# A change to a kernel

A Trainium2 kernel in raw Bass. Each change is traced through the code before it is run; then its result is given, and at the end why.

## The inputs

From the reference program:

~~~python
kernel_name = 'mk_gps_d2_gnn_r64_6ef481'
~~~

The reference program's inputs, by name, type and shape:

~~~text
x: float32 [128, 512]
src: int32 [2048]
dst: int32 [2048]
edge_weight: float32 [2048]
L0_gnn_W_gcn: float32 [2, 512, 512]
L0_gnn_b_gcn: float32 [2, 512]
L0_gnn_W_mlp: float32 [2, 512, 512]
L0_gnn_b_mlp: float32 [2, 512]
L0_mix_Wq: float32 [512, 512]
L0_mix_Wkv: float32 [1024, 512]
L0_ffn_Wg: float32 [512, 8]
L0_ffn_W1: float32 [8, 512, 1024]
L0_ffn_b1: float32 [8, 1024]
L0_ffn_W2: float32 [8, 1024, 512]
L0_ffn_b2: float32 [8, 512]
L1_gnn_W: float32 [512, 512]
L1_gnn_b: float32 [512]
L1_gnn_diffusion_weights: float32 [4]
L1_mix_W_qkv: float32 [512, 1536]
L1_mix_W_out: float32 [512, 512]
L1_mix_b_out: float32 [512]
L1_ffn_gate_w: float32 [512, 16]
L1_ffn_routing_bias: float32 [16]
L1_ffn_w1: float32 [16, 512, 1365]
L1_ffn_w2: float32 [16, 512, 1365]
L1_ffn_w3: float32 [16, 1365, 512]
L1_ffn_sw1: float32 [512, 1365]
L1_ffn_sw2: float32 [512, 1365]
L1_ffn_sw3: float32 [1365, 512]
~~~

## The kernel

This version passes the check below. Parts that the changes do not touch are left out, as marked.

~~~python
import numpy as np
import concourse.bass as bass
from concourse import mybir
ALU = mybir.AluOpType
ACT = mybir.ActivationFunctionType
AX_X = mybir.AxisListType.X
F32 = mybir.dt.float32
F32R = mybir.dt.float32r
I32 = mybir.dt.int32
P = 128
D = 512
KT = D // P
EDGES = 2048
ET = EDGES // P
EQ = 4
HEADS = 8
DH = D // HEADS
PAIRS = HEADS // 2
PW = 2 * (DH + 1)
E0 = 8
F0 = 1024
TOP0 = max(P * 2 // E0, 1)
EG = P // TOP0
GROUPS = E0 // EG
# ... lines 25 to 28 left out
NE = E1 + 1
CHUNK = [(0, 512), (512, 512), (1024, F1 - 1024)]
NC = len(CHUNK)
FT = -(-F1 // P)
JOIN = 3
JOINED = NE // JOIN * JOIN - (NE % JOIN == 0) * JOIN
assert NE - JOINED == 2
ALONE = JOIN
CARRY = [F1 * j // P * P for j in range(1, JOIN)]
CARRY = [0] + [F1 * j - c for j, c in zip(range(1, JOIN), CARRY)] + [0]
TILES = [(F1 + CARRY[j]) // P for j in range(JOIN - 1)] + [-(-(F1 + CARRY[JOIN - 1]) // P), FT]
LAST_ROWS = [P] * (JOIN - 1) + [F1 + CARRY[JOIN - 1] - (TILES[JOIN - 1] - 1) * P, F1 - (FT - 1) * P]
H_COLS = max(FT * P, F1 + max(CARRY))
DOWN = [[(0, 3), (3, 3), (6, 3), (9, n - 9)] for n in TILES]
HT_CHUNK = [[(0, 4), (4, 4), (8, n - 8)] for n in TILES]
W3_UNITS = len(DOWN[0])
UNITS = 2 * KT + W3_UNITS
SLOTS = 5
EARLY = 2
SMALL = (3 * ET, 2 * KT, 4, KT * E0, KT * E1, E1)
SETS = 2 * GROUPS * CHUNKS0
PAIRS_N = 6
SLOT = 3 * D
LN_EPS = 1e-5
ATT_EPS = 1e-6
LEAK = 0.01
TINY = 1e-37
LAST_EXPERTS = [slice(0, EG // 2), slice(EG // 2, EG)]
HALF = [slice(0, D // 2), slice(D // 2, D)]
HALF_T = [slice(0, KT // 2), slice(KT // 2, KT)]
def even(n):
    return n + n % 2
def up32(n):
    return -(-n // 32) * 32
def gps_kernel(nc, x, small_in, gcn_w, mlp_w, mlp_b, wq0, wk0, wv0, w1_0, b1_0, w2_0, b2_0,
               gnn_w, gnn_b, wq1, wk1, wv1, wout, bout, w1, w2, sw1, sw2, w3, out):
    base = up32(nc.sbuf_base)
    size_set = KT * EG * D * 4
    at_d = base + SLOTS * size_set + 32
    size_w = KT * D * 4
    size_pair = 2 * SLOT * 4
    def slot_at(i):
        return base + size_set * i
    def place(name, shape, dt, at):
        return nc.alloc_sbuf_tensor_at(name, shape, dt, offset=at)
    class Cursor:
        def __init__(self, at):
            self.at = at
        def __call__(self, name, shape, dt=F32):
            t = place(name, shape, dt, self.at)
            self.at += up32(int(np.prod(shape[1:])) * 4)
            return t
# ... lines 81 to 96 left out
    wk1_sb = c("wk1_sb", [P, KT, D])
# ... lines 98 to 117 left out
    x3 = x0
    xn = d("xn", [P, D])
    xnT = d("xnT", [P, KT, P])
    at_xT = d.at
    xT_hi = d("xT_hi", [P, KT, P], F32R)
    xT_lo = d("xT_lo", [P, KT, P], F32R)
# ... lines 124 to 127 left out
    ident = d("ident", [P, P])
# ... lines 129 to 138 left out
    def part(i):
        return small_sb[:, sum(SMALL[:i]):sum(SMALL[:i + 1])]
# ... lines 141 to 160 left out
    sums_first, x1_sum, unit_sum, mean2 = sums[:, 0:2], sums[:, 0:1], sums[:, 2:5], sums[:, 5:6]
    x1_total, minus_mean3, x3_squares = sums[:, 1:2], sums[:, 6:7], sums[:, 7:8]
# ... lines 163 to 204 left out
    ps = nc.alloc_psum_tensor("ps", [P, 8, 512], F32)
    def bank(i):
        return ps[:, i, :]
    def tiles(i):
        return ps[:, i, :].rearrange("p (t n) -> p t n", t=KT)
    def row_of(i):
        return ps[:, i:i + NC, :].rearrange("p b n -> p (b n)")[:, 0:F1]
    def half_tiles(i, b):
        return ps[:, i + b, HALF[0]].rearrange("p (t n) -> p t n", t=KT // 2)
    def half_bank(i):
        return ps[:, i, HALF[0]]
    x2_ps = [half_bank(4), half_bank(7)]
    unit_1_ps = [half_bank(2), half_bank(3)]
    wout_halves = [ps[:, 2, 0:1 + D // 2], half_bank(6)]
    x_halves = [ps[:, i, HALF[0]].rearrange("p (t n) -> p t n", t=KT // 2) for i in (0, 6)]
    mix_halves = [ps[:, i, HALF[0]].rearrange("p (t n) -> p t n", t=KT // 2) for i in (0, 7)]
    mean2_ps = ps[:, 5, 0:2]
    GATE = slice(even(F1), even(F1) + E1)
    gate1_out = ps[:, 2, even(F1) - 2 * D:even(F1) - 2 * D + E1]
    def both_halves(i):
        return ps[:, i:i + 2, HALF[0]].rearrange("p b (t n) -> p b t n", t=KT // 2)
    last_halves = [half_bank(7), half_bank(0)]
    def poly_bank(k):
        return bank(6 - k % 2)[:, 3 * P:4 * P]
    def sem(name):
        return nc.alloc_semaphore(name)
    ld_x, ld_small, ld_rows = sem("ld_x"), sem("ld_small"), sem("ld_rows")
# ... lines 232 to 244 left out
    xn_ready, xnT_ps, xnT_ready = sem("xn_ready"), sem("xnT_ps"), sem("xnT_ready")
# ... lines 246 to 248 left out
    q_ps, k_ps, v_ps = sem("q_ps"), sem("k_ps"), sem("v_ps")
# ... lines 250 to 267 left out
    x_hi_ready, x_lo_ready = sem("x_hi_ready"), sem("x_lo_ready")
# ... lines 269 to 273 left out
    N_CONSTS = 7
    RANK_STEPS = 4
    def row(v):
        return v.rearrange("(a n) -> a n", a=1)
    def set_no(g, r, w):
        return 2 * CHUNKS0 * g + CHUNKS0 * w + r
    def loads_of(n):
        return 16 * (n // SLOTS + 1)
    def used_of(n, t):
        return KT * n + t + 1
    def kind_of(e):
        return e % JOIN if e < JOINED else ALONE
    def unit_w1(e, k):
        return k if isinstance(e, int) and e == 0 else UNITS * e - KT + k
    def unit_w2(e, k):
        if isinstance(e, int) and e == 0:
            return unit_w1(0, KT + k)
        if isinstance(e, int) and e == NE - 1:
            return unit_w1(e, KT + 1 + k)
        return UNITS * e - KT + 2 * KT + k
    def unit_w3(e, u):
        if isinstance(e, int) and e == NE - 2:
            return unit_w1(NE - 1, KT if u == 0 else 2 * KT + u)
        if isinstance(e, int) and e == NE - 1:
            return unit_w1(e, 3 * KT + u)
        return UNITS * e + UNITS + u
    def pair_of_w1(e, k):
        return (k if isinstance(e, int) and e == 0 else k - KT) % PAIRS_N
    def pair_of_w2(e, k):
        if isinstance(e, int) and e in (0, NE - 1):
            return pair_of_w1(e, unit_w2(e, k) - unit_w1(e, 0))
        return (k + KT) % PAIRS_N
    def pair_of_w3(e, u):
        if isinstance(e, int) and e >= NE - 2:
            return pair_of_w1(NE - 1, unit_w3(e, u) - unit_w1(NE - 1, 0))
        return u % PAIRS_N
    block = nc.Block()
    with block as blk:
# ... lines 312 to 321 left out
            def load_set(g, r, w, t):
                slot = set_no(g, r, w) % SLOTS
                source = (w1_0, w2_0)[w]
                if set_no(g, r, w) == SETS - 1 and t == KT - 1:
                    for own, landed in zip(LAST_EXPERTS, (ld_set[slot][t], ld_last_experts)):
                        sp.dma_start(w_set[slot][:, t, own], source[g, r, :, t, own]).then_inc(landed, 16)
                    return
                sp.dma_start(w_set[slot][:, t], source[g, r, :, t]).then_inc(ld_set[slot][t], 16)
# ... lines 330 to 355 left out
            def load_up(raw, landed, w, k):
                sp.dma_start(raw[k][:], w[P * k:P * k + P, :]).then_inc(landed[k], 16)
# ... lines 358 to 365 left out
            def load_down(e, u, kind):
                t0, n = DOWN[kind][u]
                w = w3[bass.ds(e, 1)].rearrange("a p t n -> (a p) t n")
                sp.dma_start(w3_raw[u][:, 0:n], w[:, t0:t0 + n]).then_inc(ld_down[u], 16)
            def one(w, i):
                return w[bass.ds(i, 1)].rearrange("a r n -> (a r) n")
            def next_w1(e):
                for k in range(KT):
                    sp.wait_ge(lo_ready, unit_w1(e - 1, k) + 1)
                    load_up(w1_raw, ld_up[0], one(w1, e - 1), k)
            def next_w2(e):
                for k in range(KT):
                    sp.wait_ge(lo_ready, unit_w2(e - 1, k) + 1)
                    load_up(w2_raw, ld_up[1], one(w2, e - 1), k)
            def next_w3(e, kind):
                for u in range(W3_UNITS):
                    sp.wait_ge(lo_ready, unit_w3(e - 1, u) + 1)
                    load_down(e, u, kind)
# ... lines 384 to 415 left out
        def _(pool):
            pg = nc.gpsimd
            n = [0]
            def then(ins):
                n[0] += 1
                ins.then_inc(pool_seq, 1)
                pool.wait_ge(pool_seq, n[0])
# ... lines 423 to 438 left out
            def rsqrt_var(l):
                pool.wait_ge(var_ready, l + 1)
                pg.tensor_tensor(rstd[:], var_eps[:], neg_half[:], ALU.pow).then_inc(rstd_ready, 1)
# ... lines 442 to 447 left out
            def clear_pads(pairs):
                for i in pairs:
                    pg.memset(s_hi[i][:, F1:even(F1)].bitcast(F32), 0.0).then_inc(pads, 1)
                    pg.memset(s_lo[i][:, F1:even(F1)].bitcast(F32), 0.0).then_inc(pads, 1)
# ... lines 452 to 454 left out
            for k in range(KT):
                hi, lo = s_hi[pair_of_w1(0, k)][:, GATE], s_lo[pair_of_w1(0, k)][:, GATE]
                pg.tensor_copy(hi, gate1_w[:, k]).then_inc(gate_parts, 1)
                pool.wait_ge(gate_parts, 2 * k + 1)
                pg.tensor_tensor(lo, gate1_w[:, k], hi.bitcast(F32), ALU.subtract).then_inc(gate_parts, 1)
            pool.wait_ge(q_ps, 2)
            clear_pads(range(4, 5))
# ... lines 462 to 465 left out
        def _(act):
# ... lines 467 to 472 left out
            def copy_xnT(l, i):
                act.wait_ge(xnT_ps, l + 1)
                a.copy(xnT[:], tiles(i)).then_inc(xnT_ready, 1)
            def exp_q(l):
                act.wait_ge(negq_ready, l + 1)
                a.activation(neg_q[:], neg_q[:], ACT.Exp).then_inc(expq_ready, 1)
            def exp_k(l):
                act.wait_ge(negk_ready, l + 1)
                a.activation(neg_k[:], neg_k[:], ACT.Exp).then_inc(expk_ready, 1)
            def copy_v(l):
                act.wait_ge(v_ps, l + 1)
                v_in = bank(4).rearrange("p (h v) -> p h v", h=HEADS)
                if l == 0:
                    a.copy(v_aug[:, :, 0:DH], v_in).then_inc(v_ready, 1)
                else:
                    act.wait_ge(rstd_ready, 3)
                    a.activation(v_aug[:, :, 0:DH], v_in, ACT.Copy, scale=rstd[:]).then_inc(v_ready, 1)
            def copy_ah(i):
                act.wait_ge(ah_ps, i + 1)
                a.copy(ahT[:], tiles(1)).then_inc(ah_ready, 1)
            def leaked(layer):
                act.wait_ge(mlp_ps, layer + 1)
                a.mul(leak[:], bank(0), LEAK).then_inc(leak_ready, 1)
            copy_xnT(0, 0)
            act.wait_ge(y_ps, 1)
            a.copy(y[:], bank(1)).then_inc(y_ready, 1)
            exp_k(0)
            exp_q(0)
# ... lines 501 to 504 left out
            copy_xnT(1, 0)
            act.wait_ge(xn_ready, 2)
            act.dma_start(gnn_b_row[:], row(gnn_b)).then_inc(ld_gnn_b, 16)
            act.wait_ge(max0_ready, 1)
# ... lines 509 to 511 left out
                for r in range(CHUNKS0):
                    act.wait_ge(ffn_used, used_of(set_no(g, r, 0), KT - 1))
                    if CHUNKS0 * g + r > 0:
                        act.wait_ge(midT_ps, CHUNKS0 * g + r)
                    a.activation(mid[:], bank(3 + CHUNKS0 * g + r), ACT.Gelu).then_inc(mid_ready, 1)
                if g == 0:
                    act.wait_ge(ffn_used, used_of(set_no(g, 1, 1), KT - 1))
                    a.activation(unit_out[:], bank(2), ACT.Copy, accum_out=unit_sum[:, 0:1]).then_inc(unit_ready, 1)
            for b in range(2):
                act.wait_ge(unit_ps, b + 1)
                a.activation(unit_out[:, HALF[b]], unit_1_ps[b], ACT.Copy,
                             accum_out=unit_sum[:, 1 + b:2 + b]).then_inc(unit_ready, 1)
            for b in range(2):
                act.wait_ge(xnT_ps, 3 + b)
                a.copy(xnT[:, HALF_T[b]], x_halves[b]).then_inc(xnT_ready, 1)
            act.wait_ge(var_ready, 3)
            for b in range(2):
                a.copy(x2[:, HALF[b]], x2_ps[b]).then_inc(x2_ready, 1)
            def hi_up(g, pair, raw, landed, e):
                act.wait_ge(landed, 16 * (e + 1))
                if not (isinstance(g, int) and g < PAIRS_N):
                    act.wait_ge(used, g - PAIRS_N + 1)
                a.copy(s_hi[pair][:, 0:F1], raw[:]).then_inc(hi_ready, 1)
            def hi_w1(e, k):
                hi_up(unit_w1(e, k), pair_of_w1(e, k), w1_raw[k], ld_up[0][k], e)
            def hi_w2(e, k):
                hi_up(unit_w2(e, k), pair_of_w2(e, k), w2_raw[k], ld_up[1][k], e)
            def hi_w3(e, u, kind):
                n = DOWN[kind][u][1]
                act.wait_ge(ld_down[u], 16 * (e + 1))
                act.wait_ge(used, unit_w3(e, u) - PAIRS_N + 1)
                a.copy(s_hi[pair_of_w3(e, u)][:, 0:n * D], w3_raw[u][:, 0:n].rearrange("p t n -> p (t n)")).then_inc(hi_ready, 1)
            def silu(e):
                act.wait_ge(used, unit_w1(e, KT - 1) + 1)
                if not (isinstance(e, int) and e == 0):
                    act.wait_ge(h_ready, e)
                else:
                    act.wait_ge(rstd_ready, 4)
                a.activation(act_a[:], row_of(0), ACT.Silu, scale=rstd[:]).then_inc(act_ready, 1)
            def hT_to_hi(e, c, kind):
                act.wait_ge(hT_ps, NC * e + c + 1)
                t0, n = HT_CHUNK[kind][c]
                a.copy(hT_hi[:, t0:t0 + n], tiles(NC + c)[:, 0:n]).then_inc(hT_hi_ready, 1)
            exp_k(1)
            hi_w1(0, 0)
            copy_v(1)
            hi_w1(0, 1)
            act.wait_ge(zT_ps, 1)
            a.copy(zT[:], tiles(0)).then_inc(zT_ready, 1)
            exp_q(1)
            act.wait_ge(ld_wout, 16)
            for k in range(KT):
                if k > 1:
                    act.wait_ge(wout_sum_ready, k - 1)
                a.activation((xn, gnn)[k % 2][:], wout_sb[:, k, 2:2 + D], ACT.Copy, accum_out=wout_sum[:, k]).then_inc(wout_sum_ready, 1)
            for b in range(2):
                act.wait_ge(mixT_ps, 1 + b)
                a.copy(mixT[:, HALF_T[b]], mix_halves[b]).then_inc(mixT_ready, 1)
                if b == 0:
                    hi_w1(0, 2)
            act.wait_ge(x1_ready, 1)
            act.wait_ge(wout_sum_ready, KT)
            a.activation(xn[:], x1[:], ACT.Copy, accum_out=x1_total).then_inc(x1_total_ready, 1)
            hi_w1(0, 3)
            for b in range(2):
                act.wait_ge(xnT_ps, 5 + b)
                a.copy(xT_hi[:, HALF_T[b]], half_tiles(3, b)).then_inc(x_hi_ready, 1)
            act.wait_ge(xn_ready, 6)
            act.wait_ge(x1_total_ready, 1)
            a.activation(xn[:], x3[:], ACT.Square, scale=D ** -0.5, accum_out=x3_squares).then_inc(squares_ready, 1)
            act.wait_ge(q_ps, 2)
            act.wait_ge(k_ps, 2)
            hi_w2(0, 0)
            act.wait_ge(v_ps, 2)
            act.wait_ge(gnn1_ps, 1)
            hi_w2(0, 1)
            hi_w2(0, 2)
            hi_w2(0, 3)
            act.wait_ge(negmax1_ready, 1)
            a.activation(weights1[:, 1:1 + E1], logits1[:], ACT.Exp, bias=small[:, 0:1]).then_inc(exp1_ready, 1)
# ... lines 592 to 628 left out
            def last_hT_to_hi(c, u):
                act.wait_ge(used, unit_w3(last - 1, u) + 1)
                hT_to_hi(last, c, ALONE)
# ... lines 632 to 639 left out
        def _(dve):
            v = nc.vector
            n_seq = [0]
            def then(ins):
                n_seq[0] += 1
                ins.then_inc(seq, 1)
                dve.wait_ge(seq, n_seq[0])
            def variance(x_in):
                then(v.bn_stats(stats[:, 0:6], x_in))
                then(v.bn_aggr(mean_var[:], stats[:, 0:6]))
                v.tensor_scalar(var_eps[:], mean_var[:, 1:2], LN_EPS, None, ALU.add).then_inc(var_ready, 1)
            def normalise(l, x_in):
                dve.wait_ge(rstd_ready, l + 1)
                v.tensor_scalar(xn[:], x_in, mean_var[:, 0:1], rstd[:], ALU.subtract, ALU.mult).then_inc(xn_ready, 1)
            def layernorm(l, x_in):
                variance(x_in)
                normalise(l, x_in)
            def half_stats(x_in, b):
                then(v.bn_stats(stats[:, 6 * b:6 * b + 6], x_in))
            def halves_variance(x_in):
                for b in range(2):
                    half_stats(x_in[b], b)
                then(v.bn_aggr(mean_var[:], stats[:]))
                v.tensor_scalar(var_eps[:], mean_var[:, 1:2], LN_EPS, None, ALU.add).then_inc(var_ready, 1)
            def scale_xT():
                dve.wait_ge(scale_ps, 1)
                dve.wait_ge(xnT_ready, 4)
                v.tensor_tensor(xsT[:], xnT[:], bank(2)[:, 0:P].unsqueeze(1).to_broadcast([P, KT, P]),
                                ALU.mult).then_inc(xsT_ready, 1)
            def scaled_keys():
                dve.wait_ge(k_ps, 2)
                v.tensor_scalar(neg_k[:], bank(3), rstd[:], 0.0, ALU.mult, ALU.min).then_inc(negk_ready, 1)
                then(v.tensor_scalar(k_phi[:], bank(3), rstd[:], 0.0, ALU.mult, ALU.max))
                scale_xT()
                dve.wait_ge(expk_ready, 2)
                v.tensor_tensor(k_phi[:], k_phi[:], neg_k[:], ALU.add).then_inc(kphi_ready, 1)
            def negative(ready, i, neg, done):
                dve.wait_ge(*ready)
                v.tensor_scalar(neg[:], bank(i), 0.0, None, ALU.min).then_inc(done, 1)
            def phi(z, ready, i, neg, done):
                dve.wait_ge(*ready)
                v.scalar_tensor_tensor(z, bank(i), 0.0, neg[:], ALU.max, ALU.add).then_inc(done, 1)
            def negative_q(l):
                negative((q_ps, l + 1), 2, neg_q, negq_ready)
            def phi_q(l):
                phi(q_phi[:].rearrange("p a n -> p (a n)"), (expq_ready, l + 1), 2, neg_q, qphi_ready)
            def negative_k(l):
                negative((k_ps, l + 1), 3, neg_k, negk_ready)
            def phi_k(l):
                phi(k_phi[:], (expk_ready, l + 1), 3, neg_k, kphi_ready)
            def keep_diagonal(l):
                dve.wait_ge(kv_ps, l + 1)
                kv = ps[:, 5:7, 0:2 * PW].rearrange("p b (i c) -> p b i c", i=2)
                own = kv_diag[:].rearrange("p (b i) c -> p b i c", i=2)
                for half in range(2):
                    rows, cols = slice(DH * half, DH * half + DH), slice(PW // 2 * half, PW // 2 * half + PW // 2)
                    last = v.tensor_copy(own[rows, :, :, cols], kv[rows, :, :, cols])
                last.then_inc(kv_ready, 1)
            def attended(l):
                dve.wait_ge(att_ps, l + 1)
                o = ps[:, 3:5, 0:2 * PW].rearrange("p b (h c) -> p b h c", h=HEADS // 2)
                r = recip[:].rearrange("p (b h) -> p b h", b=2)
                then(v.tensor_scalar(r, o[:, :, :, DH], ATT_EPS, None, ALU.add))
                then(v.reciprocal(recip[:], recip[:]))
                v.tensor_tensor(mix[:].rearrange("p (b h c) -> p b h c", b=2, c=DH), o[:, :, :, 0:DH],
                                r.unsqueeze(3).to_broadcast([P, 2, HEADS // 2, DH]), ALU.mult).then_inc(mix_ready, 1)
            def attended_half(b):
                dve.wait_ge(att_ps, 2 + b)
                o = ps[:, 3 + b, 0:2 * PW].rearrange("p (h c) -> p h c", h=HEADS // 2)
                r = recip[:, HEADS // 2 * b:HEADS // 2 * b + HEADS // 2]
                then(v.tensor_scalar(r, o[:, :, DH], ATT_EPS, None, ALU.add))
                then(v.reciprocal(r, r))
                v.tensor_tensor(mix[:, HALF[b]].rearrange("p (h c) -> p h c", c=DH), o[:, :, 0:DH],
                                r.unsqueeze(2).to_broadcast([P, HEADS // 2, DH]), ALU.mult).then_inc(mix_ready, 1)
            def leaky(layer):
                dve.wait_ge(leak_ready, layer + 1)
                v.tensor_tensor(gnn[:], bank(0), leak[:], ALU.max).then_inc(gnn_ready, 1)
            def gcn_bias(layer):
                dve.wait_ge(gcn_ps, layer + 1)
                v.tensor_tensor(gcnT[:], tiles(7), gcn_bT_sb[:, layer].unsqueeze(2).to_broadcast([P, KT, P]),
                                ALU.add).then_inc(gcn_ready, 1)
            def lo_up(g, pair, raw):
                dve.wait_ge(hi_ready, g + 1)
                v.tensor_tensor(s_lo[pair][:, 0:F1], raw[:], s_hi[pair][:, 0:F1].bitcast(F32), ALU.subtract).then_inc(lo_ready, 1)
            def lo_w1(e, k):
                lo_up(unit_w1(e, k), pair_of_w1(e, k), w1_raw[k])
            def lo_w2(e, k):
                lo_up(unit_w2(e, k), pair_of_w2(e, k), w2_raw[k])
            def lo_w3(e, u, kind):
                n = DOWN[kind][u][1] * D
                dve.wait_ge(hi_ready, unit_w3(e, u) + 1)
                pair = pair_of_w3(e, u)
                v.tensor_tensor(s_lo[pair][:, 0:n], w3_raw[u][:, 0:n // D].rearrange("p t n -> p (t n)"),
                                s_hi[pair][:, 0:n].bitcast(F32), ALU.subtract).then_inc(lo_ready, 1)
            def fill_attention():
                v.memset(kv_diag[:], 0.0)
                v.memset(v_aug[:, :, DH:DH + 1], 1.0)
# ... lines 737 to 748 left out
                def of_edge(t):
                    return t[:, EQ * q:EQ * q + EQ].bitcast(F32).unsqueeze(2).to_broadcast([P, EQ, P])
# ... lines 751 to 765 left out
            then(v.tensor_tensor(deg[:, 2:3], deg[:, 1:2], deg[:, 3:4], ALU.mult))
            v.tensor_scalar(adj1[:], adj1[:], deg[:, 2:3], None, ALU.mult).then_inc(adj1_ready, 1)
            negative_k(0)
            dve.wait_ge(adjT_ps, 1)
            v.tensor_scalar(adjT[:], bank(5)[:, 0:P], deg[:, 2:3], None, ALU.mult)
            v.tensor_tensor(cnt[:, 1], bank(5)[:, P:2 * P], cnt[:, 0], ALU.add).then_inc(adjT_ready, 1)
            def power(k):
                dve.wait_ge(poly_ps, k)
                v.tensor_copy(poly_a[:, k], poly_bank(k)).then_inc(poly_ready, 1)
                dve.wait_ge(poly_ready, k + 1)
                then(v.scalar_tensor_tensor(polyT[:], poly_a[:, k], diff_w[:, k:k + 1], polyT[:], ALU.mult, ALU.add))
# ... lines 777 to 784 left out
            then(v.reciprocal(small[:, 5:6], small[:, 4:5]))
            v.tensor_scalar(poly_a[:, 0], cnt[:, 1], small[:, 5:6], None, ALU.mult).then_inc(poly_ready, 1)
            then(v.tensor_scalar(polyT[:], ident[:], diff_w[:, 0:1], None, ALU.mult))
            phi_q(0)
# ... lines 789 to 793 left out
            dve.wait_ge(poly_ps, 3)
            v.scalar_tensor_tensor(polyT[:], poly_bank(3), diff_w[:, 3:4], polyT[:], ALU.mult, ALU.add).then_inc(poly_ready, 1)
            attended(0)
            dve.wait_ge(mix_ready, 1)
# ... lines 798 to 803 left out
            then(v.reduce_max(small[:, 2:3], bank(1)[:, 0:E0], AX_X))
            v.tensor_scalar(small[:, 0:1], small[:, 2:3], -1.0, None, ALU.mult).then_inc(max0_ready, 1)
            dve.wait_ge(exp0_ready, 1)
            then(v.reciprocal(small[:, 3:4], small[:, 1:2]))
            v.tensor_scalar(probs0[:], probs0[:], small[:, 3:4], None, ALU.mult).then_inc(probs_ready, 1)
            dve.wait_ge(probs_bc, 1)
            def choose(g):
# ... lines 811 to 820 left out
                v.tensor_tensor(hot_gate[g][:], hot_tok[g][:], own.unsqueeze(2).to_broadcast([P, EG, TOP0]),
                                ALU.mult).then_inc(hot_gate_ready, 1)
            def copy_exT(g):
                dve.wait_ge(gather_ps, g + 1)
                v.tensor_copy(exT[g][:], tiles(1)).then_inc(exT_ready, 1)
            def copy_scatter(g):
                dve.wait_ge(gateT_ps, g + 1)
                v.tensor_copy(scatter[g][:], bank(1)[:, 0:P]).then_inc(scatter_ready, 1)
            def copy_midT(g, r):
                dve.wait_ge(midT_ps, CHUNKS0 * g + r + 1)
                v.tensor_copy(midT[r][:], tiles(0)).then_inc(midT_ready, 1)
            choose(0)
            v.memset(sums_first[:, 1:2], 0.0)
            v.tensor_scalar(x1_sum, mean_var[:, 0:1], float(D), None, ALU.mult)
            copy_exT(0)
            choose(1)
            copy_scatter(0)
            copy_midT(0, 0)
            copy_exT(1)
            copy_midT(0, 1)
            copy_scatter(1)
            dve.wait_ge(poly_sums_ps, 1)
            v.tensor_copy(poly_sums, bank(1)[0:1, 0:P]).then_inc(poly_sums_ready, 1)
            copy_midT(1, 0)
            copy_midT(1, 1)
            dve.wait_ge(mean2_ps_ready, 1)
            then(v.tensor_scalar(mean2, mean2_ps[:, 0:1], mean2_ps[:, 1:2], 1.0 / D, ALU.add, ALU.mult))
            for b in range(2):
                dve.wait_ge(ffn0_ps, b + 1)
                v.tensor_scalar(xn[:, HALF[b]], x2_ps[b], mean2, None, ALU.subtract).then_inc(xn_ready, 1)
            halves_variance(x2_ps)
            fill_attention()
            dve.wait_ge(rstd_ready, 3)
            v.tensor_scalar(scaled_polyT, polyT[:], rstd[:], None, ALU.mult).then_inc(scaled_poly_ready, 1)
            scaled_keys()
            lo_w1(0, 0)
            lo_w1(0, 1)
            keep_diagonal(1)
            negative_q(1)
            phi_q(1)
            dve.wait_ge(x2_ready, 2)
            dve.wait_ge(ld_l1_rows, 16)
            then(v.tensor_tensor(x1[:], x2[:], bout_all[:], ALU.add))
            attended_half(0)
            attended_half(1)
            dve.wait_ge(gnn1_ps, 1)
            v.scalar_tensor_tensor(x1[:], bank(1), 0.0, x1[:], ALU.max, ALU.add).then_inc(x1_ready, 1)
            dve.wait_ge(x1_ready, 1)
            lo_w1(0, 2)
            dve.wait_ge(x1_total_ready, 1)
            dve.wait_ge(wout_ps, 1)
            then(v.tensor_tensor(minus_mean3, wout_halves[0][:, 0:1], x1_total, ALU.add))
            then(v.tensor_scalar(minus_mean3, minus_mean3, -1.0 / D, None, ALU.mult))
            for b in range(2):
                dve.wait_ge(wout_ps, b + 1)
                v.scalar_tensor_tensor(x3[:, HALF[b]], wout_halves[b][:, 1 - b:1 - b + D // 2], minus_mean3, x1[:, HALF[b]],
                                       ALU.add, ALU.add).then_inc(xn_ready, 1)
            v.memset(h[:, F1:even(H_COLS)], 0.0)
            for b in range(2):
                dve.wait_ge(x_hi_ready, b + 1)
                v.tensor_tensor(xT_lo[:, HALF_T[b]], half_tiles(3, b), xT_hi[:, HALF_T[b]].bitcast(F32),
                                ALU.subtract).then_inc(x_lo_ready, 1)
            lo_w1(0, 3)
            dve.wait_ge(squares_ready, 1)
            v.tensor_scalar(var_eps[:], x3_squares, LN_EPS, None, ALU.add).then_inc(var_ready, 1)
            def gated(e, kind, carries):
                dve.wait_ge(act_ready, e + 1)
                dve.wait_ge(used, unit_w2(e, KT - 1) + 1)
                if not (isinstance(e, int) and e == 0):
                    dve.wait_ge(hT_ps, NC * e)
                at = CARRY[kind]
                if at:
                    left = TILES[kind - 1] * P
                    v.tensor_copy(h[:, 0:at], h[:, left:left + at]).then_inc(carry_ready, 1)
                    dve.wait_ge(carry_ready, carries)
                v.scalar_tensor_tensor(h[:, at:at + F1], act_a[:], weights1[:, bass.ds(e, 1)], row_of(NC),
                                       ALU.mult, ALU.mult).then_inc(h_ready, 1)
            def hT_to_lo(e, c, kind):
                dve.wait_ge(hT_hi_ready, NC * e + c + 1)
                t0, n = HT_CHUNK[kind][c]
                v.tensor_tensor(hT_lo[:, t0:t0 + n], tiles(NC + c)[:, 0:n], hT_hi[:, t0:t0 + n].bitcast(F32),
                                ALU.subtract).then_inc(hT_lo_ready, 1)
            def router_max():
                dve.wait_ge(used, unit_w1(0, KT - 1) + 1)
                dve.wait_ge(rstd_ready, 4)
                v.tensor_copy(weights1[:, 0:1], rstd[:])
                then(v.scalar_tensor_tensor(logits1[:], gate1_out, rstd[:], gate1_b, ALU.mult, ALU.add))
                then(v.reduce_max(small[:, 2:3], logits1[:], AX_X))
                v.tensor_scalar(small[:, 0:1], small[:, 2:3], -1.0, None, ALU.mult).then_inc(negmax1_ready, 1)
            def router():
                other = logits1[:].unsqueeze(1).to_broadcast([P, E1, E1])
# ... lines 912 to 948 left out
            def carries_by(e):
                return e // JOIN * (JOIN - 1) + e % JOIN
# ... lines 951 to 980 left out
            for b in range(2):
                dve.wait_ge(last_ps, b + 1)
                v.tensor_tensor(xn[:, HALF[b]], last_halves[b], x3[:, HALF[b]], ALU.add).then_inc(out_ready, 1)
        @blk.tensor
        def _(pe):
            t_ = nc.tensor
            mm = t_.matmul
            def transpose_x(l, i):
                pe.wait_ge(xn_ready, l + 1)
                for k in range(KT):
                    last = t_.transpose(tiles(i)[:, k], xn[:, P * k:P * k + P], ident[:])
                last.then_inc(xnT_ps, 1)
            def transpose_halves(l, rows, to):
                for b in range(2):
                    pe.wait_ge(xn_ready, 2 * l - 1 + b)
                    for k in range(KT // 2):
                        at = P * (KT // 2 * b + k)
                        last = t_.transpose(to[b][:, k], rows[:, at:at + P], ident[:])
                    last.then_inc(xnT_ps, 1)
            def project_q(w, rows, ms=range(KT)):
                for m in ms:
                    for k in range(KT):
                        last = mm(tiles(2)[:, m], w[:, k, P * m:P * m + P], rows[:, k], start=(k == 0), stop=(k == KT - 1))
                if KT - 1 in ms:
                    last.then_inc(q_ps, 1)
            def project_kv(i, done, w, ks=range(KT)):
                for k in ks:
                    last = mm(bank(i), xnT[:, k], w[:, k], start=(k == 0), stop=(k == KT - 1))
                if KT - 1 in ks:
                    last.then_inc(done, 1)
            def keys_values(l):
                pe.wait_ge(kphi_ready, l + 1)
                pe.wait_ge(v_ready, l + 1)
                for p in range(PAIRS):
                    last = mm(ps[:, 5 + p // 2, PW * (p % 2):PW * (p % 2) + PW], k_phi[:, P * p:P * p + P],
                              v_aug[:, 2 * p:2 * p + 2].rearrange("p h c -> p (h c)"), start=True, stop=True)
                last.then_inc(kv_ps, 1)
            def attend(l):
                pe.wait_ge(kv_ready, l + 1)
                pe.wait_ge(qphi_ready, l + 1)
                for p in range(PAIRS):
                    last = mm(ps[:, 3 + p // 2, PW * (p % 2):PW * (p % 2) + PW], q_phi[:, p], kv_diag[:, p], start=True, stop=True)
                    if l == 1 and p == PAIRS // 2 - 1:
                        last.then_inc(att_ps, 1)
                last.then_inc(att_ps, 1)
            def neighbours(rows, i, done, adj=adjT):
                for k in range(KT):
                    last = mm(tiles(i)[:, k], rows[:, P * k:P * k + P], adj[:], start=True, stop=True)
                last.then_inc(done, 1)
            def count_edges(q):
                pe.wait_ge(hot_ready, q + 1)
                for t in range(EQ):
                    last = mm(bank(7)[:, 0:3 * P], hot_src[q % 2][:, t], hot_dst[q % 2][:, t].rearrange("p a n -> p (a n)"),
                              start=(q == 0 and t == 0), stop=(q == ET // EQ - 1 and t == EQ - 1))
                last.then_inc(hot_used, 1)
            def power(k):
                pe.wait_ge(poly_ready, k)
                if k == 1:
                    last = t_.transpose(poly_bank(1), poly_a[:, 0], ident[:])
                else:
                    last = mm(poly_bank(k), poly_a[:, 0], poly_a[:, k - 1], start=True, stop=True)
                last.then_inc(poly_ps, 1)
            def gcn_product():
                pe.wait_ge(ld_gcn[1], 16)
                pe.wait_ge(ah_ready, 1)
                pe.wait_ge(gcn_ready, 1)
                for m in range(KT):
                    for k in range(KT):
                        last = mm(tiles(7)[:, m], gcn1_sb[:, k, P * m:P * m + P], ahT[:, k], start=(k == 0), stop=(k == KT - 1))
                last.then_inc(gcn_ps, 1)
            def mlp_bias(layer):
                mm(bank(0), ones[0:1, :], mlp_b_row[:, layer], start=True, stop=False)
            def mlp_product(layer):
                pe.wait_ge(ld_mlp[layer], 16)
                pe.wait_ge(gcn_ready, layer + 1)
                for k in range(KT):
                    last = mm(bank(0), gcnT[:, k], mlp_w_sb[layer][:, k], start=False, stop=(k == KT - 1))
                last.then_inc(mlp_ps, 1)
            def bias1(g, r):
                mm(bank(3 + CHUNKS0 * g + r), group_rows[:, g], b1_rows[r][:], start=True, stop=True)
            def bias2(g):
                if g == 0:
                    mm(bank(2), group_rows[:, g], b2_rows[:], start=True, stop=True)
                    return
                for b in range(2):
                    mm(unit_1_ps[b], group_rows[:, g], b2_rows[:, HALF[b]], start=True, stop=True)
            def keep_warm(steps, i):
                for _ in range(steps):
                    mm(tiles(i), ident[:], ones[:].unsqueeze(1).to_broadcast([P, KT, P]), start=True, stop=True)
            def keep_warm_briefly(steps, i):
                for _ in range(steps):
                    mm(tiles(i)[:, 0], ident[:], ones[:], start=True, stop=True)
# ... lines 1073 to 1076 left out
            keep_warm_briefly(2, 7)
            pe.wait_ge(xnT_ready, 1)
            pe.wait_ge(ld_k, 16)
            project_kv(3, k_ps, wk0_sb, range(2))
# ... lines 1081 to 1129 left out
            def gather(g):
                pe.wait_ge(tok_ready, g + 1)
                for k in range(KT):
                    last = mm(tiles(1)[:, k], xn[:, P * k:P * k + P], hot_tok[g][:].rearrange("p j t -> p (j t)"),
                              start=True, stop=True)
                last.then_inc(gather_ps, 1)
            def transpose_gate(g):
                pe.wait_ge(hot_gate_ready, g + 1)
                pe.wait_ge(exT_ready, g + 1)
                t_.transpose(bank(1)[:, 0:P], hot_gate[g][:].rearrange("p j t -> p (j t)"), ident[:]).then_inc(gateT_ps, 1)
            def ffn_up(g, r, t):
                n = set_no(g, r, 0)
                pe.wait_ge(ld_set[n % SLOTS][t], loads_of(n))
                for j in range(EG):
                    own = slice(TOP0 * j, TOP0 * j + TOP0)
                    last = mm(bank(3 + CHUNKS0 * g + r)[own], exT[g][:, t, own], w_set[n % SLOTS][:, t, j], start=False, stop=True,
                              skip_group_check=True)
                last.then_inc(ffn_used, 1)
            def transpose_mid(g, r):
                pe.wait_ge(mid_ready, CHUNKS0 * g + r + 1)
                if CHUNKS0 * g + r > 0:
                    pe.wait_ge(midT_ready, CHUNKS0 * g + r)
                for k in range(KT):
                    last = t_.transpose(tiles(0)[:, k], mid[:, P * k:P * k + P], ident[:])
                last.then_inc(midT_ps, 1)
            def ffn_down(g, r, t):
                n = set_no(g, r, 1)
                pe.wait_ge(ld_set[n % SLOTS][t], loads_of(n))
                for j in range(EG):
                    own = slice(TOP0 * j, TOP0 * j + TOP0)
                    last = mm(bank(2)[own], midT[r][:, t, own], w_set[n % SLOTS][:, t, j], start=False, stop=True,
                              skip_group_check=True)
                last.then_inc(ffn_used, 1)
# ... lines 1163 to 1166 left out
                def experts(b, js):
                    for j in js:
                        own = slice(TOP0 * j, TOP0 * j + TOP0)
                        last = mm(unit_1_ps[b][own], midT[r][:, t, own], w_set[n % SLOTS][:, t, j, HALF[b]], start=False, stop=True,
                                  skip_group_check=True)
                    return last
# ... lines 1173 to 1182 left out
            def scatter_first():
                pe.wait_ge(scatter_ready, 1)
                for b in range(2):
                    mm(x2_ps[b], ident[:], x1[:, HALF[b]], start=True, stop=True)
                    pe.wait_ge(unit_ready, 1)
                    mm(x2_ps[b], scatter[0][:], unit_out[:, HALF[b]], start=False, stop=True, skip_group_check=True)
            def mean_of_x1_and_first():
                mm(mean2_ps, ident[:], sums_first, start=True, stop=True)
                mm(mean2_ps[:, 0:1], scatter[0][:], unit_sum[:, 0:1], start=False, stop=True, skip_group_check=True)
            def scatter_last(b):
                mm(x2_ps[b], scatter[1][:], unit_out[:, HALF[b]], start=False, stop=True, skip_group_check=True).then_inc(ffn0_ps, 1)
            def mean_of_last():
                mm(mean2_ps, scatter[1][:], unit_sum[:, 1:3], start=False, stop=True, skip_group_check=True).then_inc(mean2_ps_ready, 1)
# ... lines 1196 to 1238 left out
            for t in range(KT - 1):
                ffn_down_halves(1, t)
                if t < KT - 2:
                    keep_warm(1, 1)
            pe.wait_ge(ld_gnn_b, 16)
            mm(bank(1), poly_sums, gnn_b_row[:], start=True, stop=False)
            ffn_down_halves(1, KT - 1)
            pe.wait_ge(unit_ready, 2)
            scatter_last(0)
            pe.wait_ge(unit_ready, 3)
            mean_of_last()
            scatter_last(1)
            transpose_halves(2, xn, x_halves)
            pe.wait_ge(ld_k, 32)
            for b in range(2):
                pe.wait_ge(xnT_ready, 3 + b)
                project_kv(3, k_ps, wk1_sb, range(2 * b, 2 * b + 2))
            pe.wait_ge(rstd_ready, 3)
            t_.transpose(bank(2)[:, 0:P], rstd[:].to_broadcast([P, P]), ident[:]).then_inc(scale_ps, 1)
            pe.wait_ge(ld_v, 32)
            pe.wait_ge(x2_ready, 2)
            project_kv(4, v_ps, wv1_sb)
            pe.wait_ge(scaled_poly_ready, 1)
            neighbours(xn, 0, zT_ps, scaled_polyT)
            pe.wait_ge(ld_q, 32)
            pe.wait_ge(xsT_ready, 1)
            project_q(wq1_sb, xsT, range(KT // 2))
            keys_values(1)
            project_q(wq1_sb, xsT, range(KT // 2, KT))
            def diffused(ks, cols=slice(0, D)):
                for k in ks:
                    last = mm(bank(1)[:, cols], zT[:, k], gnn_w_sb[:, k, cols], start=False, stop=(k == KT - 1 and cols == HALF[1]))
                return last
# ... lines 1272 to 1276 left out
            def transpose_mix(b):
                pe.wait_ge(mix_ready, 2 + b)
                for k in range(KT // 2):
                    at = P * (KT // 2 * b + k)
                    last = t_.transpose(mix_halves[b][:, k], mix[:, at:at + P], ident[:])
                last.then_inc(mixT_ps, 1)
            def project_out(b, ks):
                cols = (slice(1, 2 + D // 2), slice(2 + D // 2, 2 + D))[b]
                for k in ks:
                    last = mm(wout_halves[b], mixT[:, k], wout_sb[:, k, cols], start=(k == 0), stop=(k == KT - 1))
                if KT - 1 in ks:
                    last.then_inc(wout_ps, 1)
            transpose_mix(0)
            diffused(range(3, KT), HALF[1]).then_inc(gnn1_ps, 1)
            pe.wait_ge(ld_wout, 16)
            pe.wait_ge(wout_sum_ready, KT)
            pe.wait_ge(mixT_ready, 1)
            project_out(0, range(2))
            transpose_mix(1)
            project_out(1, range(2))
            pe.wait_ge(mixT_ready, 2)
            project_out(0, range(2, KT))
            project_out(1, range(2, KT))
            transpose_halves(3, x3, [half_tiles(3, b) for b in range(2)])
            def up(g, pair, i, k):
                pe.wait_ge(lo_ready, g + 1)
                if isinstance(g, int) and g == 2:
                    pe.wait_ge(x_hi_ready, 2)
                hi, lo = s_hi[pair], s_lo[pair]
                last_cols = E1 if isinstance(g, int) and g < KT else 0
                chunks = [(c0, even(n) + (last_cols if c0 + n == F1 else 0)) for c0, n in CHUNK]
                for c0, n in chunks:
                    for w in (hi, lo):
                        mm(bank(i + c0 // D)[:, 0:n], xT_hi[:, k], w[:, c0:c0 + n], start=(k == 0 and w is hi), stop=False)
                if isinstance(g, int) and g in (0, 2):
                    pe.wait_ge(x_lo_ready, g // 2 + 1)
                for c0, n in chunks:
                    last = mm(bank(i + c0 // D)[:, 0:n], xT_lo[:, k], hi[:, c0:c0 + n], start=False, stop=(k == KT - 1))
                last.then_inc(used, 1)
            def up_w1(e, k):
                if k == 0 and not (isinstance(e, int) and e == 0):
                    pe.wait_ge(act_ready, e)
                up(unit_w1(e, k), pair_of_w1(e, k), 0, k)
            def up_w2(e, k):
                if k == 0 and not (isinstance(e, int) and e == 0):
                    pe.wait_ge(hT_lo_ready, NC * e)
                up(unit_w2(e, k), pair_of_w2(e, k), NC, k)
            def transpose_h(e, c, kind):
                pe.wait_ge(h_ready, e + 1)
                t0, n = HT_CHUNK[kind][c]
                for t in range(n):
                    last = t_.transpose(tiles(NC + c)[:, t], h[:, P * (t0 + t):P * (t0 + t) + P], ident[:])
                last.then_inc(hT_ps, 1)
# ... lines 1330 to 1344 left out
            pe.wait_ge(gate_parts, 2 * KT)
            pe.wait_ge(x_hi_ready, 1)
            for k in range(KT):
                up_w1(0, k)
            for k in range(KT):
                up_w2(0, k)
            def body(e, kind):
                up_w1(e, 0)
                up_w1(e, 1)
                transpose_h(e - 1, 0, kind)
                up_w1(e, 2)
                transpose_h(e - 1, 1, kind)
                up_w1(e, 3)
                transpose_h(e - 1, 2, kind)
                for u in range(W3_UNITS):
                    down(e - 1, u, kind)
                for k in range(KT):
                    up_w2(e, k)
# ... lines 1363 to 1399 left out
def by_tile(w):
    return np.ascontiguousarray(w.reshape(-1, P, w.shape[-1]).transpose(1, 0, 2))
def down_rows(ws):
    full = np.zeros((NE, FT * P, D), ws[0].dtype)
    for e0 in range(0, JOINED, JOIN):
        rows = np.concatenate(ws[e0:e0 + JOIN])
        first = 0
        for j in range(JOIN):
            own = rows[first:first + TILES[j] * P]
            full[e0 + j, :len(own)] = own
            first += TILES[j] * P
    for e in range(JOINED, NE):
        full[e, :F1] = ws[e]
    return full.reshape(NE, FT, P, D).swapaxes(1, 2)
def laid_out(i):
# ... lines 1415 to 1419 left out
    small += [i["L0_gnn_b_gcn"].reshape(2 * KT, P).T, np.tile(i["L1_gnn_diffusion_weights"], (P, 1))]
    small += [by_tile(i[k]).reshape(P, -1) for k in ("L0_ffn_Wg", "L1_ffn_gate_w")]
    small += [np.tile(i["L1_ffn_routing_bias"], (P, 1))]
# ... lines 1423 to 1435 left out
def kernel(**inputs):
# ... lines 1437 to 1440 left out
    for name, laid in laid_out({k: np.asarray(v) for k, v in inputs.items()}).items():
        a = np.ascontiguousarray(laid)
        arrays[f"in_{name}"] = a
        args.append(nc.dram_tensor(f"in_{name}", a.shape, mybir.dt.from_np(a.dtype), kind="ExternalInput").ap())
    args.append(nc.dram_tensor("out_x", (P, D), F32, kind="ExternalOutput").ap())
# ... lines 1446 to 1449 left out
~~~

## The check

Each version is built for the chip and then run in the instruction-level simulator with its race detector on. The run must end, and the outputs must be finite and agree with the reference within bounds. A version can fail by a data race, a semaphore race, a deadlock, NaN or inf, wrong values, a read of memory that it has not written, or a refusal by the build. The simulator fills memory that was never written with NaN and refuses most reads of bytes that still belong to an earlier tile. The race detector takes semaphore waits and drains, with what follows from them, as order. Queue order serves between TensorE's matmuls and transposes, except in the row-tile case below; on another engine it does not order a compute instruction's write after an earlier compute instruction's read, whatever the distance. It also counts as data races, when nothing orders them, two engines on one PSUM bank and 32-partition quadrant, reads included; two matmuls from different row tiles of one tiling mode into one bank and quadrant; and two Pool instructions in which different Q7 cores both read or both write the same 16 partitions, the cores being counted from each operand's start partition. A wait on an engine's compute instruction covers its earlier compute instructions. Most reads of SBUF or PSUM bytes last written under another tensor's name are refused, padding included.

## Change 1, to the kernel above

~~~diff
--- before.py
+++ after.py
@@ -56,6 +56,7 @@
 LAST_EXPERTS = [slice(0, EG // 2), slice(EG // 2, EG)]
 HALF = [slice(0, D // 2), slice(D // 2, D)]
 HALF_T = [slice(0, KT // 2), slice(KT // 2, KT)]
+FIRST = [(0, slice(0, 1)), (0, slice(1, 2)), (1, slice(2, 4))]
 def even(n):
     return n + n % 2
 def up32(n):
@@ -521,9 +522,10 @@
                 act.wait_ge(unit_ps, b + 1)
                 a.activation(unit_out[:, HALF[b]], unit_1_ps[b], ACT.Copy,
                              accum_out=unit_sum[:, 1 + b:2 + b]).then_inc(unit_ready, 1)
-            for b in range(2):
-                act.wait_ge(xnT_ps, 3 + b)
-                a.copy(xnT[:, HALF_T[b]], x_halves[b]).then_inc(xnT_ready, 1)
+            for i, (b, ts) in enumerate(FIRST):
+                act.wait_ge(xnT_ps, 3 + i)
+                own = slice(ts.start - KT // 2 * b, ts.stop - KT // 2 * b)
+                a.copy(xnT[:, ts], x_halves[b][:, own]).then_inc(xnT_ready, 1)
             act.wait_ge(var_ready, 3)
             for b in range(2):
                 a.copy(x2[:, HALF[b]], x2_ps[b]).then_inc(x2_ready, 1)
@@ -573,10 +575,11 @@
             act.wait_ge(wout_sum_ready, KT)
             a.activation(xn[:], x1[:], ACT.Copy, accum_out=x1_total).then_inc(x1_total_ready, 1)
             hi_w1(0, 3)
-            for b in range(2):
-                act.wait_ge(xnT_ps, 5 + b)
-                a.copy(xT_hi[:, HALF_T[b]], half_tiles(3, b)).then_inc(x_hi_ready, 1)
-            act.wait_ge(xn_ready, 6)
+            for i, (b, ts) in enumerate(FIRST):
+                act.wait_ge(xnT_ps, 6 + i)
+                own = slice(ts.start - KT // 2 * b, ts.stop - KT // 2 * b)
+                a.copy(xT_hi[:, ts], half_tiles(3, b)[:, own]).then_inc(x_hi_ready, 1)
+            act.wait_ge(xn_ready, 7)
             act.wait_ge(x1_total_ready, 1)
             a.activation(xn[:], x3[:], ACT.Square, scale=D ** -0.5, accum_out=x3_squares).then_inc(squares_ready, 1)
             act.wait_ge(q_ps, 2)
@@ -663,7 +666,7 @@
                 v.tensor_scalar(var_eps[:], mean_var[:, 1:2], LN_EPS, None, ALU.add).then_inc(var_ready, 1)
             def scale_xT():
                 dve.wait_ge(scale_ps, 1)
-                dve.wait_ge(xnT_ready, 4)
+                dve.wait_ge(xnT_ready, 5)
                 v.tensor_tensor(xsT[:], xnT[:], bank(2)[:, 0:P].unsqueeze(1).to_broadcast([P, KT, P]),
                                 ALU.mult).then_inc(xsT_ready, 1)
             def scaled_keys():
@@ -845,9 +848,11 @@
             copy_midT(1, 1)
             dve.wait_ge(mean2_ps_ready, 1)
             then(v.tensor_scalar(mean2, mean2_ps[:, 0:1], mean2_ps[:, 1:2], 1.0 / D, ALU.add, ALU.mult))
-            for b in range(2):
+            for b, ts in FIRST:
                 dve.wait_ge(ffn0_ps, b + 1)
-                v.tensor_scalar(xn[:, HALF[b]], x2_ps[b], mean2, None, ALU.subtract).then_inc(xn_ready, 1)
+                cols = slice(P * ts.start, P * ts.stop)
+                own = slice(P * (ts.start - KT // 2 * b), P * (ts.stop - KT // 2 * b))
+                v.tensor_scalar(xn[:, cols], x2_ps[b][:, own], mean2, None, ALU.subtract).then_inc(xn_ready, 1)
             halves_variance(x2_ps)
             fill_attention()
             dve.wait_ge(rstd_ready, 3)
@@ -869,15 +874,14 @@
             lo_w1(0, 2)
             dve.wait_ge(x1_total_ready, 1)
             dve.wait_ge(wout_ps, 1)
-            then(v.tensor_tensor(minus_mean3, wout_halves[0][:, 0:1], x1_total, ALU.add))
-            then(v.tensor_scalar(minus_mean3, minus_mean3, -1.0 / D, None, ALU.mult))
+            then(v.tensor_scalar(minus_mean3, wout_halves[0][:, 0:1], x1_total, -1.0 / D, ALU.add, ALU.mult))
             for b in range(2):
                 dve.wait_ge(wout_ps, b + 1)
                 v.scalar_tensor_tensor(x3[:, HALF[b]], wout_halves[b][:, 1 - b:1 - b + D // 2], minus_mean3, x1[:, HALF[b]],
                                        ALU.add, ALU.add).then_inc(xn_ready, 1)
             v.memset(h[:, F1:even(H_COLS)], 0.0)
             for b in range(2):
-                dve.wait_ge(x_hi_ready, b + 1)
+                dve.wait_ge(x_hi_ready, b + 2)
                 v.tensor_tensor(xT_lo[:, HALF_T[b]], half_tiles(3, b), xT_hi[:, HALF_T[b]].bitcast(F32),
                                 ALU.subtract).then_inc(x_lo_ready, 1)
             lo_w1(0, 3)
@@ -990,12 +994,11 @@
                 for k in range(KT):
                     last = t_.transpose(tiles(i)[:, k], xn[:, P * k:P * k + P], ident[:])
                 last.then_inc(xnT_ps, 1)
-            def transpose_halves(l, rows, to):
-                for b in range(2):
-                    pe.wait_ge(xn_ready, 2 * l - 1 + b)
-                    for k in range(KT // 2):
-                        at = P * (KT // 2 * b + k)
-                        last = t_.transpose(to[b][:, k], rows[:, at:at + P], ident[:])
+            def transpose_parts(rows_ready, rows, to):
+                for i, (b, ts) in enumerate(FIRST):
+                    pe.wait_ge(xn_ready, rows_ready[i])
+                    for t in range(ts.start, ts.stop):
+                        last = t_.transpose(to[b][:, t - KT // 2 * b], rows[:, P * t:P * t + P], ident[:])
                     last.then_inc(xnT_ps, 1)
             def project_q(w, rows, ms=range(KT)):
                 for m in ms:
@@ -1248,11 +1251,11 @@
             pe.wait_ge(unit_ready, 3)
             mean_of_last()
             scatter_last(1)
-            transpose_halves(2, xn, x_halves)
+            transpose_parts((3, 4, 5), xn, x_halves)
             pe.wait_ge(ld_k, 32)
-            for b in range(2):
-                pe.wait_ge(xnT_ready, 3 + b)
-                project_kv(3, k_ps, wk1_sb, range(2 * b, 2 * b + 2))
+            for i, (b, ts) in enumerate(FIRST):
+                pe.wait_ge(xnT_ready, 3 + i)
+                project_kv(3, k_ps, wk1_sb, range(ts.start, ts.stop))
             pe.wait_ge(rstd_ready, 3)
             t_.transpose(bank(2)[:, 0:P], rstd[:].to_broadcast([P, P]), ident[:]).then_inc(scale_ps, 1)
             pe.wait_ge(ld_v, 32)
@@ -1297,11 +1300,11 @@
             pe.wait_ge(mixT_ready, 2)
             project_out(0, range(2, KT))
             project_out(1, range(2, KT))
-            transpose_halves(3, x3, [half_tiles(3, b) for b in range(2)])
+            transpose_parts((6, 6, 7), x3, [half_tiles(3, b) for b in range(2)])
             def up(g, pair, i, k):
                 pe.wait_ge(lo_ready, g + 1)
-                if isinstance(g, int) and g == 2:
-                    pe.wait_ge(x_hi_ready, 2)
+                if isinstance(g, int) and g in (1, 2):
+                    pe.wait_ge(x_hi_ready, g + 1)
                 hi, lo = s_hi[pair], s_lo[pair]
                 last_cols = E1 if isinstance(g, int) and g < KT else 0
                 chunks = [(c0, even(n) + (last_cols if c0 + n == F1 else 0)) for c0, n in CHUNK]
~~~

### Trace

1. The diff, hunk by hunk.
- `FIRST` is added: parts (half 0, tile 0), (half 0, tile 1), (half 1, tiles 2 and 3).
- Scalar engine, layer 1 input: two copies of `x_halves` (banks 0 and 6) into `xnT` become three. They wait on `xnT_ps` 3, 4, 5, and `xnT_ready` then gains three.
- Scalar engine, last layer norm: two copies of `half_tiles(3, b)` (banks 3 and 4) into `xT_hi` become three. They wait on `xnT_ps` 6, 7, 8, and `xn_ready` 6 becomes 7.
- `scale_xT` waits for `xnT_ready` 5 in place of 4.
- Vector engine: three subtractions from `x2_ps` (banks 4 and 7) into `xn`.
- Vector engine: two operations on `minus_mean3` become one, and the `x_hi_ready` wait becomes `b + 2`.
- `transpose_halves` becomes `transpose_parts`, with explicit counts on `xn_ready`.
- Call with (3, 4, 5), then three `project_kv` parts on `xnT_ready` 3, 4, 5.
- Call with (6, 6, 7) for `x3`; `up` now waits `x_hi_ready` at units 1 and 2.

2. The new constant and slices. For part 0, `own = slice(0 - 0, 1 - 0)` = 0:1. For part 1 it is 1:2. For part 2 it is slice(2 - 2, 4 - 2) = 0:2. Each `x_halves[b]` has shape [P, 2, 128], so every slice is in bounds and matches `xnT[:, ts]`. In the subtractions the columns are 0:128, 128:256 and 256:512 of `xn`, read from columns 0:128, 128:256 and 0:256 of the half banks. Together they cover all 512 columns.

3. Counts on `xn_ready`. `transpose_x(l, i)` uses `l + 1`, and the scalar engine waits `act.wait_ge(xn_ready, 2)` before layer 1, so 2 is the value before the subtractions. They bring it to 3, 4, 5, and the two `x3` writes bring it to 6 and 7. The tuple (6, 6, 7) is right, since parts 0 and 1 both lie in the first `x3` half. The final scalar wait at 7 means all of `x3`. These counts agree.

4. Counts on `xnT_ps` and `xnT_ready`. Two increments each come earlier: those of `xnT_ps` from the two `transpose_x` calls, those of `xnT_ready` from `copy_xnT(0, 0)` and `copy_xnT(1, 0)`. The first `transpose_parts` raises `xnT_ps` to 3, 4, 5 and the second to 6, 7, 8, as the scalar waits expect. `xnT_ready` reaches 3, 4, 5. `scale_xT` reads all four tiles and waits for 5, the last. `project_kv` at part 0 reads tile 0 after 3, at part 1 tile 1 after 4, and at part 2 tiles 2 and 3 after 5. `start=(k == 0)` and `stop=(k == KT - 1)` still occur once each, and `k_ps` is incremented only where 3 is in `ks`. No deadlock appears in these chains.

5. PSUM banks in the first transposition. Question: can the scalar read of part 0 meet the TensorE write of part 1? `x_halves` is `ps[:, i, HALF[0]]` for i in (0, 6), so half 0 is all in bank 0. TensorE does:
- `pe.wait_ge(xn_ready, 3)`, transpose tile 0 into bank 0 columns 0:128, `xnT_ps` becomes 3.
- `pe.wait_ge(xn_ready, 4)`, transpose tile 1 into bank 0 columns 128:256, `xnT_ps` becomes 4.
- `pe.wait_ge(xn_ready, 5)`, transpose tiles 2 and 3 into bank 6, `xnT_ps` becomes 5.

The scalar engine does `act.wait_ge(xnT_ps, 3)`, then `a.copy(xnT[:, 0:1], x_halves[0][:, 0:1])`, a read of bank 0 on all 128 partitions. That read needs only the first transpose. The second transpose needs only the second vector subtraction.

6. Looking for an order between the two. A path from the scalar read to the part 1 transpose would go through `xnT_ready`, which the read increments to 3. TensorE first waits on it at `pe.wait_ge(xnT_ready, 3 + i)`, after all of `transpose_parts`. The other route is `xn_ready` 4: the vector engine's second subtraction waits only for `ffn0_ps` 1, and before that for nothing produced by this copy. The reverse direction, part 1 before the read, would need `xnT_ps` 4, but the first copy waits for 3. Neither direction is ordered. The columns are disjoint, but the Trainium skill's page on PSUM says that a TensorE write and a scalar read of the same bank and quadrant collide even at disjoint columns, and that the hardware does not arbitrate. The check also counts this as a data race. The old code had one increment per bank: the scalar read bank 0 while TensorE wrote bank 6.

7. The same question for the second transposition. `half_tiles(3, 0)` is in bank 3. Parts 0 and 1 both wait for `xn_ready` 6, so the transpose of tile 1 follows that of tile 0 directly. The scalar copy of tile 0 waits for `xnT_ps` 6 and reads bank 3. No TensorE wait on `x_hi_ready` precedes the part 1 transpose; the first is `pe.wait_ge(x_hi_ready, 1)` before `up_w1(0, k)`. This is a second unordered pair, in bank 3.

8. Vector reads in these sections. The first two subtractions read bank 4 after `ffn0_ps` 1, whose increment is on `scatter_last(0)`. TensorE then writes bank 5 in `mean_of_last` and bank 7 in `scatter_last(1)`. The third subtraction waits for `ffn0_ps` 2, so bank 7 is finished. For `xT_lo`, b = 0 waits for `x_hi_ready` 2, meaning both tiles of bank 3 have been copied, while the scalar's third copy is in bank 4. At b = 1 the wait is 3. No conflict there.

9. The fused operation. `minus_mean3` becomes (`wout_halves[0][:, 0:1]` + `x1_total`) * (-1/512), which is the old result. It has one PSUM input, a [P, 1] pointer scalar and an immediate, the same form as the `mean2` line. `then` waits for completion before `minus_mean3` is read as a scalar. `x1_total` is ordered by `x1_total_ready`. This closes.

10. `up`. Unit 0 reads `xT_hi[:, 0]` after `x_hi_ready` 1; unit 1 reads tile 1 after 2; unit 2 reads tile 2 after 3, and unit 3 follows. `xT_lo` tiles 0 and 1 come after `x_lo_ready` 1, tiles 2 and 3 after 2. All are covered.

11. Weighing. Slices, counts and arithmetic are consistent, so neither a hang nor wrong arithmetic is expected. The fault met first is in bank 0: the TensorE transpose of tile 1 against the scalar copy of tile 0, with no semaphore path either way. The pair in bank 3 repeats it later. Both pairs are unordered on every schedule and both lie in printed lines. The forecast is a data race through a PSUM bank conflict.

Verdict before the run: it fails with a data race (chance of passing: 3 in 100).

### Result

The version failed with a data race.

~~~text
PsumBankConflict: PSUM bank conflict (core 0): Activation READ(ps) and the earlier PE WRITE(ps) both use PSUM bank 0, partitions 0-31, and nothing orders them: the earlier instruction is PE instruction #330 and engine Activation is only synchronized with PE instructions through #329.
Prior Instruction I-2365 :  PE Matmult wait:S[xn_ready]>=4 out=[dt.float32@ps_set+128:[[4096, 128], [1, 128]]] in=[dt.float32@ident_106_set:[[128, 128], [1, 128]], dt.float32@xn_99_set+128:[[512, 128], [1, 128]]] start_tensor_calc=True stop_tensor_calc=True is_transpose=True tile_size=(128, 128) tile_position=(0, 0)  update:S[xnT_ps]++1
Current Instruction I-719 : ACT TensorCopy wait:S[xnT_ps]>=3 out=[dt.float32@xnT_100_set:[[512, 128], [1, 128]]] in=[dt.float32@ps_set:[[4096, 128], [1, 128]]]  update:S[xnT_ready]++1
~~~

## Trying a fix

Steps 5 to 7 already found this fault. The message's PE instruction #330, I-2365, is the tile 1 transpose into `ps_set+128`; Activation's I-719 copies tile 0 after `xnT_ps` 3, covering PE only through #329. The repair here orders tile 1's transpose after that copy, in bank 0 and likewise bank 3.

~~~diff
--- before.py
+++ after.py
@@ -995,7 +995,9 @@
                     last = t_.transpose(tiles(i)[:, k], xn[:, P * k:P * k + P], ident[:])
                 last.then_inc(xnT_ps, 1)
-            def transpose_parts(rows_ready, rows, to):
+            def transpose_parts(rows_ready, rows, to, copied, first_copy):
                 for i, (b, ts) in enumerate(FIRST):
                     pe.wait_ge(xn_ready, rows_ready[i])
+                    if i == 1:
+                        pe.wait_ge(copied, first_copy)
                     for t in range(ts.start, ts.stop):
                         last = t_.transpose(to[b][:, t - KT // 2 * b], rows[:, P * t:P * t + P], ident[:])
@@ -1252,5 +1254,5 @@
             mean_of_last()
             scatter_last(1)
-            transpose_parts((3, 4, 5), xn, x_halves)
+            transpose_parts((3, 4, 5), xn, x_halves, xnT_ready, 3)
             pe.wait_ge(ld_k, 32)
             for i, (b, ts) in enumerate(FIRST):
@@ -1301,5 +1303,5 @@
             project_out(0, range(2, KT))
             project_out(1, range(2, KT))
-            transpose_parts((6, 6, 7), x3, [half_tiles(3, b) for b in range(2)])
+            transpose_parts((6, 6, 7), x3, [half_tiles(3, b) for b in range(2)], x_hi_ready, 1)
             def up(g, pair, i, k):
                 pe.wait_ge(lo_ready, g + 1)
~~~

Waiting for `xnT_ready` 3 and `x_hi_ready` 1 puts each tile 1 transpose after the copy of tile 0. Each copy needs only `xnT_ps` 3 or 6, already raised by tile 0, so no cycle arises. Part 2 uses another bank, 6 or 4, and needs no wait. The risk is a left-out wait that still uses an old count of `xn_ready`, `xnT_ps`, `xnT_ready` or `x_hi_ready`; the printed ones agree, so a pass is likely. Chance of passing: 90 in 100.

The patched version passed the check.

The pass confirms that the two waits order both tile 1 transposes after the copies of tile 0; no run tested either wait alone, and the patched version was not run on a chip. The patch cures the fault and keeps the three parts. It gives up the overlap of TensorE's tile 1 transpose with the scalar copy of tile 0. Giving tile 1 its own bank would be another place to mend: for the first call, bank 2 is free once `unit_ready` is 3.

## Why change 1 failed

The rule stands in the check's text and on the Trainium skill's PSUM page: two engines on one bank and quadrant conflict when nothing orders them, whatever the columns. Before the change each half had its own bank and its own increment, so the scalar engine read one bank while TensorE wrote the other. After it, tiles 0 and 1 share a bank, and the increment after tile 0 lets the scalar copy start while nothing holds back the transpose of tile 1.

A chip would be exposed too: the skill page reports `PSUM_COLLISION` (status 1004) and wrong data in colliding reads when the accesses overlap. The failing version was not run on a chip.

The trace in hindsight. Steps 5 and 6 decided it, and they hold: they named bank 0, the tile 1 transpose and the tile 0 copy. Step 7's second pair, in bank 3, was not reported because the run stopped earlier; the code shows it, and the patched version orders it with its own wait. The patched version leaves the three subtractions, the fused `minus_mean3`, the `xT_lo` lines and the waits in `up` as the change wrote them, and its pass supports steps 8 to 10. No deciding step rested on left-out lines.

To carry over. When one signalled PSUM transfer is split into smaller ones so that a reader can start earlier, check that the producer's next write goes to another bank or quadrant, or that a wait orders it before or after the read; disjoint columns of one bank and quadrant do not separate two engines.
